# A change to a kernel

A Trainium2 kernel in raw Bass. Each change is traced through the code before it is run; then its result is given, and at the end why.

## The inputs

From the reference program:

~~~python
kernel_name = 'mk_gnn_ffn_d1_gnn_r8_648e0a'
~~~

The reference program's inputs, by name, type and shape:

~~~text
x: float32 [6250, 256]
src: int32 [106250]
dst: int32 [106250]
L0_gnn_Wq: float32 [256, 25]
L0_gnn_bq: float32 [25]
L0_gnn_Wk: float32 [256, 25]
L0_gnn_bk: float32 [25]
L0_ffn_gamma: float32 [256]
L0_ffn_beta: float32 [256]
L0_ffn_Wr: float32 [256, 8]
L0_ffn_br: float32 [8]
L0_ffn_W1: float32 [8, 256, 512]
L0_ffn_b1: float32 [8, 512]
L0_ffn_W2: float32 [8, 512, 256]
L0_ffn_b2: float32 [8, 256]
~~~

## The kernel

This version passes the check below. Parts that the changes do not touch are left out, as marked.

~~~python
import concourse.bass as bass
from concourse import mybir
from contextlib import ExitStack
F32 = mybir.dt.float32
BF16 = mybir.dt.bfloat16
I32 = mybir.dt.int32
I16 = mybir.dt.int16
U32 = mybir.dt.uint32
ALU = mybir.AluOpType
ACT = mybir.ActivationFunctionType
X_AXIS = mybir.AxisListType.X
XY_AXIS = mybir.AxisListType.XY
AT_LEAST = "sem-ge"
P = 128
N = 6250
D = 256
S = 25
E_IN = 106250
NE = 8
H = 512
EPS = 1e-5
NT = -(-N // P)
LAST = N - (NT - 1) * P
CH = 7
NCH = NT // CH
CHROWS = CH * P
NULL_T = NT
NTX = NT + 1
PAD_DST = NT * P - 1
G = 4
GE = G * P
NG = -(-E_IN // GE)
GP = NG // 2
FULLP = E_IN // (2 * GE)
RESTE = E_IN - FULLP * 2 * GE
BAND = P // G
ROW = D + 1 + S
W1COLS = D + 1
# ... lines 39 to 44 stand in the diff
BIG = 1e30
DK = 5.0
CAP = 6528
ST = 256
MROW = D + 4
XE_ROWS = NE * CAP
OUT_ROWS = N + ST
def build(nc, x, src, dst, Wq, bq, Wk, bk, gamma, beta, Wr, br, W1, b1, W2, b2, out):
    ctx = ExitStack()
    with ctx:
        def sb(name, shape, dt=F32):
            return ctx.enter_context(nc.sbuf_tensor(name, shape, dt))
        def sem(name):
            return ctx.enter_context(nc.semaphore(name))
        ctx.enter_context(nc.allow_non_contiguous_dma(reason="small columns of weights"))
# ... lines 60 to 66 stand in the diff
        dstcol = sb("dstcol", [P, NG, G])
        ident = sb("ident", [P, P])
        pen = sb("pen", [P, P], BF16)
        tri = sb("tri", [P, P], BF16)
        ones = sb("ones", [P, P])
        ones_b = sb("ones_b", [P, P], BF16)
        iota8 = sb("iota8", [P, NE])
        ecap = sb("ecap", [P, NE])
        tok = sb("tok", [P, NT])
        itemidx = sb("itemidx", [P, ICOLS])
# ... lines 77 to 83 stand in the diff
        brb = sb("brb", [P, NE])
        wrg = sb("wrg", [P, 2, NE])
        lbias = sb("lbias", [P, NE])
        betas = sb("betas", [P, 2, P])
        gcol = sb("gcol", [P, 2])
        bcol = sb("bcol", [P, 2])
# ... lines 90 to 95 stand in the diff
        w2s = arena_b[:, 2048:4096].rearrange("p (e c d) -> p e c d", e=2, c=4)
        b2b = arena_b[:, 4096:6144].rearrange("p (e d) -> p e d", e=NE)
        b1c = arena_b[:, 6144:6144 + 4 * NE]
        xrows = arena_b[:, 6400:6400 + 2 * MROW].rearrange("p (k r) -> p k r", k=2)
        xT = arena_b[:, 7000:7512].rearrange("p (c n) -> p c n", c=2)
        hT = arena_b[:, 7600:8624].rearrange("p (m n) -> p m n", m=4)
# ... lines 102 to 113 stand in the diff
        xnT = arena_a[:, 7300:7300 + 2 * D].rearrange("p (b c n) -> p b c n", b=2, c=2)
        xlT = sb("xlT", [P, 2, 2, P])
        st = sb("st", [P, 2, CH, 6])
        mv = sb("mv", [P, 2, CH, 2])
        lnv = sb("lnv", [P, 2, CH])
        rstd = sb("rstd", [P, 2, CH])
        gmax = sb("gmax", [P, 2])
        gmin = sb("gmin", [P, 2])
        ghl = sb("ghl", [P, 2, 2], I32)
# ... lines 123 to 129 left out
        diag = sb("diag", [P, 4, GP])
# ... lines 131 to 162 left out
        cnt_i = sb("cnt_i", [1, NE], I32)
        nst_i = sb("nst_i", [1, NE], I32)
# ... lines 165 to 167 left out
        eend = sb("eend", [1, NE + 1], I32)
# ... lines 169 to 171 left out
        wtok = sb("wtok", [P, 2])
        tokB = sb("tokB", [P, 2], I32)
        b1e = sb("b1e", [P, 4])
        ps = ctx.enter_context(nc.psum_tensor("pb", [P, 8 * 512], F32))
        pb = [ps[:, i * 512:(i + 1) * 512] for i in range(8)]
# ... lines 177 to 192 stand in the diff
        s_qs = sem("s_qs"); s_qt = sem("s_qt"); s_qTs = sem("s_qTs"); s_kts = sem("s_kts"); s_mask = sem("s_mask")
        s_sc = sem("s_sc"); s_mx = sem("s_mx"); s_mn = sem("s_mn"); s_nb = sem("s_nb"); s_md = sem("s_md")
        s_ms = sem("s_ms"); s_p = sem("s_p"); s_al = sem("s_al"); s_pt = sem("s_pt"); s_pts = sem("s_pts")
        s_pv = sem("s_pv"); s_acc = sem("s_acc")
        tk_v = sem("tk_v"); tk_a = sem("tk_a"); tk_p = sem("tk_p"); tk_g = sem("tk_g"); tk_s = sem("tk_s")
        a_x = [sem(f"a_x{i}") for i in range(2)]
        a_o = [sem(f"a_o{i}") for i in range(2)]
        a_v = sem("a_v"); a_wr = sem("a_wr"); a_lb = sem("a_lb"); a_x2 = sem("a_x2"); a_rl = sem("a_rl")
        a_st = sem("a_st"); a_mv = sem("a_mv"); a_ln = sem("a_ln"); a_rs = sem("a_rs")
        a_xn = sem("a_xn"); a_tp = sem("a_tp"); a_ev = sem("a_ev"); a_lg = sem("a_lg"); a_df = sem("a_df")
        a_ex = sem("a_ex"); a_as = sem("a_as"); a_pos = sem("a_pos"); a_slot = sem("a_slot")
        a_sc = [sem(f"a_sc{i}") for i in range(2)]
        a_cnt = sem("a_cnt"); a_tail = sem("a_tail")
        b_w = [sem(f"b_w{i}") for i in range(2)]
        b_c = sem("b_c"); b_v = sem("b_v"); b_rl = sem("b_rl"); b_eq = sem("b_eq"); b_ws = sem("b_ws")
        b_tl = sem("b_tl"); b_tok = sem("b_tok"); b_b1 = sem("b_b1"); b_xt = sem("b_xt"); b_xe = sem("b_xe")
        b_h = sem("b_h"); b_g = sem("b_g"); b_y = sem("b_y"); b_meta = sem("b_meta")
        b_ys = sem("b_ys"); b_yb = sem("b_yb"); b_sc = [sem(f"b_sc{i}") for i in range(2)]
# ... lines 211 to 230 left out
        def last_quad(eng):
            return eng.value_load(incl_i[0:1, NG + 1:NG + 2], min_val=NG // 4 - 1, max_val=NG * NT // 4)
        def counter(eng, k):
            known = {}
            def number(j):
                if j not in known:
                    known[j] = 4 * k + j if isinstance(k, int) else eng.to_reg(k * 4 + j)
                return known[j]
            return number
        def expert_ends(eng, e):
            lo = eng.value_load(eend[0:1, bass.ds(e, 1)], min_val=0, max_val=NE * 25)
            hi = eng.value_load(eend[0:1, bass.ds(e + 1, 1)], min_val=1, max_val=NE * 25)
            return lo, hi
        def x_tiles(ap, lo, n):
# ... lines 245 to 276 stand in the diff
                sp.sem_inc(xg_free, 1)
                sp.dma_start(idx[:, (v + AHEAD) % ISLOTS, :], srccol[:, bass.ds(g + AHEAD, 1), :].rearrange("p o g -> p (o g)"))\
                    .then_inc(s_idx[(v + AHEAD) % ISLOTS], 16)
            def load_x(c, b, last=False):
                if not last:
                    sp.dma_start(xr[:, b, :, :], x_tiles(x, c * CHROWS, CH)).then_inc(a_x[b], 16)
                else:
                    sp.dma_start(xr[:, b, 0:CH - 1, :], x_tiles(x, c * CHROWS, CH - 1)).then_inc(a_x[b], 16)
                    sp.dma_start(xr[0:LAST, b, CH - 1, :], x[(NT - 1) * P:N, :]).then_inc(a_x[b], 16)
            sp.wait_ge(s_m0, 1)
            load_x(0, 0)
            load_x(1, 1)
            with sp.Fori(0, NG // ISLOTS - 1) as k:
# ... lines 290 to 292 left out
            sp.wait_ge(s_acc, n_items + 2)
# ... lines 294 to 332 left out
            with sp.Fori(0, NE) as e:
                lo, hi = expert_ends(sp, e)
                first = sp.snap(e * CAP - lo * ST)
                with sp.Fori(lo, hi) as i:
# ... lines 337 to 340 left out
                    sp.dma_start(xrows[:, :, :], xe_dram[bass.ds(row, ST), :]
                                 .rearrange("(k p) r -> p k r", p=P)).then_inc(b_rl, 16)
            hi = sp.value_load(eend[0:1, NE:NE + 1], min_val=1, max_val=NE * 25)
            sp.wait_ge(b_xt, hi)
            sp.wait_ge(b_meta, hi)
            sp.sem_inc(tk_s, 1)
            sp.dma_start(xrows[:, :, :], xe_dram[0:ST, :].rearrange("(k p) r -> p k r", p=P)).then_inc(b_rl, 16)
            sp.wait_ge(b_rl, hi * 16 + 16)
            sp.sem_inc(tk_s, 1)
            for k in range(2):
                sp.wait_ge(b_sc[k], hi * 16 + 16)
                sp.sem_inc(tk_s, 1)
        @block.gpsimd
# ... lines 354 to 359 stand in the diff
            cst(g.memset(ones_b[:, :], 1.0))
            cst(g.memset(tri[:, :], 1.0))
            cst(g.memset(vmask[:, :], 1.0))
            cst(g.memset(tail[:, :, :], 0.0))
            g.wait_ge(s_cst, 7)
            g.affine_select(out=ident[:, :], in_=ident[:, :], compare_op=ALU.not_equal, fill=1.0, base=0,
                            pattern=[[-1, P]], channel_multiplier=1).then_inc(s_id, 1)
            g.affine_select(out=pen[:, :], in_=pen[:, :], compare_op=ALU.not_equal, fill=-BIG, base=0,
                            pattern=[[-1, P]], channel_multiplier=1).then_inc(s_id, 1)
            g.affine_select(out=tri[:, :], in_=tri[:, :], compare_op=ALU.is_gt, fill=0.0, base=0,
                            pattern=[[1, P]], channel_multiplier=-1).then_inc(s_id, 1)
            g.affine_select(out=vmask[:, :], in_=vmask[:, :], compare_op=ALU.is_ge, fill=0.0, base=LAST - 1,
                            pattern=[[0, 1]], channel_multiplier=-1).then_inc(s_id, 1)
            g.iota(tail[:, :, D:D + 1], [[P, 2]], base=N, channel_multiplier=1,
                   allow_small_or_imprecise_dtypes=True).then_inc(s_id, 1)
            g.memset(tail[:, :, D + 3:D + 4], -1.0).then_inc(s_id, 1)
            g.iota(itemidx[:, :], [[P, ICOLS]], base=0, channel_multiplier=1,
                   allow_small_or_imprecise_dtypes=True).then_inc(s_id, 1)
            g.iota(iota8[:, :], [[1, NE]], base=0, channel_multiplier=0,
                   allow_small_or_imprecise_dtypes=True).then_inc(s_id, 1)
            g.iota(ecap[:, :], [[CAP, NE]], base=0, channel_multiplier=0,
                   allow_small_or_imprecise_dtypes=True).then_inc(s_id, 1)
            g.iota(tok[:, :], [[P, NT]], base=0, channel_multiplier=1,
                   allow_small_or_imprecise_dtypes=True).then_inc(s_id, 1)
            g.memset(acc[:, NULL_T, :], 0.0).then_inc(s_id, 1)
            g.memset(m_all[:, NULL_T:NTX], 0.0).then_inc(s_id, 1)
            g.iota(iota_p[:, :], [[1, P]], base=0, channel_multiplier=0,
# ... lines 387 to 403 stand in the diff
                slot = v % XSLOTS
                g.wait_ge(s_idx[v], 16 * (k + 1))
                g.wait_ge(xg_free, gr + 1)
                g.sem_inc(tk_g, 1)
                for j in range(G):
                    g.indirect_dma_start(
                        out=xg[:, slot * G + j, :], out_offset=None, in_=rows_dram[:, :],
                        in_offset=bass.IndirectOffsetOnAxis(ap=idx[:, v, j:j + 1], axis=0)).then_inc(s_g[slot], 16)
                if not first:
                    landed = ISLOTS // XSLOTS * k + (v - 1) // XSLOTS + 1
                    g.wait_ge(s_g[(v - 1) % XSLOTS], 16 * G * landed)
# ... lines 415 to 450 left out
            def add_rows(e):
                lo, hi = expert_ends(g, e)
                for k in range(2):
                    g.wait_ge(b_sc[k], lo * 16 + 16)
                    g.sem_inc(tk_g, 1)
                with g.Fori(lo, hi) as i:
                    for k in range(2):
                        g.wait_ge(b_yb, i * 2 + k + 1)
                        g.sem_inc(tk_g, 1)
                        g.indirect_dma_start(
                            out=out[:, :], in_=ybuf[:, k, :], in_offset=None,
                            out_offset=bass.IndirectOffsetOnAxis(ap=tokB[:, k:k + 1], axis=0),
                            compute_op=ALU.add).then_inc(b_sc[k], 16)
            add_rows(0)
            with g.Fori(0, NE // 2 - 1) as k:
                for b in range(2):
                    load_w(2 * k + 2 + b, b)
                    add_rows(2 * k + 1 + b)
# ... lines 469 to 491 stand in the diff
            v.wait_ge(s_rawf, 2)
            dg = rawf[0:GP, 1, :].rearrange("p (h n) -> p h n", h=2)
            v.tensor_reduce(gmin[0:GP, :], dg, axis=X_AXIS, op=ALU.min).then_inc(s_eng0, 1)
            v.tensor_reduce(gmax[0:GP, :], dg, axis=X_AXIS, op=ALU.max).then_inc(s_eng0, 1)
            v.wait_ge(s_eng0, 2)
            v.tensor_copy(ghl[0:GP, 0, :], gmax[0:GP, :]).then_inc(s_eng0, 1)
            v.tensor_copy(ghl[0:GP, 1, :], gmin[0:GP, :]).then_inc(s_eng0, 1)
            v.wait_ge(s_eng0, 4)
            v.tensor_scalar(ghl[0:GP, :, :], ghl[0:GP, :, :], 7, None, ALU.arith_shift_right).then_inc(s_eng0, 1)
            v.wait_ge(s_eng0, 5)
            v.tensor_copy(ghf[0:GP, 1, :], ghl[0:GP, 1, :]).then_inc(s_eng0, 1)
            v.tensor_tensor(ghf[0:GP, 0, :], ghl[0:GP, 0, :], ghl[0:GP, 1, :], ALU.subtract).then_inc(s_eng0, 1)
            v.wait_ge(s_eng0, 7)
            v.tensor_scalar(ghf[0:GP, 0, :], ghf[0:GP, 0, :], 1.0, None, ALU.add).then_inc(s_grp, 1)
            v.wait_ge(s_grp, 1)
            v.wait_ge(s_id, 12)
            for k in range(2):
# ... lines 509 to 562 stand in the diff
            v.tensor_tensor(basef[:, :], incl[:, :], cntb[:, 0, :], ALU.subtract).then_inc(s_eng0, 1)
            v.tensor_copy(incl_i[:, 0:NG], incl[0:1, :]).then_inc(s_eng0, 1)
            for o, more in ((NG, 3), (NG + 2, P + 5)):
                v.tensor_scalar(incl_i[:, o:o + 1], incl[0:1, NG - 1:NG], float(more), None, ALU.add).then_inc(s_ci, 1)
            v.wait_ge(s_ci, 2)
# ... lines 568 to 570 left out
            v.tensor_scalar(incl_i[:, NG + 1:NG + 2], incl_i[:, NG:NG + 1], -1.0, None, ALU.add).then_inc(s_ci, 1)
            v.wait_ge(s_eng0, 10)
            v.tensor_tensor(delta[:, :], cntb[:, 1, :], basef[:, :], ALU.subtract).then_inc(s_eng0, 1)
            v.wait_ge(s_eng0, 11)
            v.tensor_scalar(stepw[:, 0:1], delta[:, 0:1], 1.0, float(TBITS), ALU.mult, ALU.add).then_inc(s_eng0, 1)
            v.tensor_tensor(stepw[:, 1:NG], delta[:, 1:NG], delta[:, 0:NG - 1], ALU.subtract).then_inc(s_eng0, 1)
            v.wait_ge(s_eng0, 13)
            v.tensor_scalar(stepw[:, 1:NG], stepw[:, 1:NG], float(TBITS), None, ALU.add).then_inc(s_eng0, 1)
            v.wait_ge(s_eng0, 14)
# ... lines 580 to 582 left out
            with v.Fori(0, columns) as c:
                free = v.to_reg(c + 1)
                v.scalar_tensor_tensor(out=gsel[:, :], in0=basef[:, :], scalar=col(itemidx, c), in1=stepw[:, :],
                                       op0=ALU.is_le, op1=ALU.mult, accum_out=col(icode, c))\
                    .wait_op(s_gs, free, AT_LEAST).then_inc(s_gs, 1)
            v.wait_ge(s_gs, columns + 1)
            v.sem_inc(tk_v, 1)
            v.tensor_tensor(icode[:, :], icode[:, :], itemidx[:, :], ALU.add).then_inc(s_eng0, 1)
            v.tensor_scalar(ivalid[:, :], itemidx[:, :], incl[:, NG - 1:NG], None, ALU.is_lt).then_inc(s_eng0, 1)
            null = float(NULL_T + TBITS * (NG - 1))
            v.wait_ge(s_eng0, 16)
# ... lines 594 to 614 stand in the diff
                for j in range(G):
                    ins = v.tensor_scalar(mask[:, i % 2, j, :], iota_p[:, :], first_node[:, bass.ds(t, 1)],
# ... lines 617 to 623 stand in the diff
                v.wait_ge(s_sc, done)
                v.tensor_reduce(mx[:, :], score_banks[:, :, :], axis=XY_AXIS, op=ALU.max).then_inc(s_mx, 1)
                v.tensor_tensor(mnew[:, :], m_all[:, bass.ds(tile(i), 1)], mx[:, :], ALU.max)\
                    .wait_op(s_mx, done, AT_LEAST).then_inc(s_mn, 1)
                v.wait_ge(s_mn, done)
                v.tensor_scalar(nbias[:, i % 2:i % 2 + 1], mnew[:, :], -1.0 / DK, None, ALU.mult).then_inc(s_nb, 1)
            def keep_maximum(i, t, before, done):
                m = m_all[:, bass.ds(t, 1)]
                ins = v.tensor_tensor(mdiff[:, i % 2:i % 2 + 1], m, mnew[:, :], ALU.subtract)
                if before is not None:
                    ins.wait_op(s_al, before, AT_LEAST)
                ins.then_inc(s_md, 1)
                v.tensor_tensor(m, m, mnew[:, :], ALU.max).wait_op(s_md, done, AT_LEAST).then_inc(s_ms, 1)
            def quad(k):
                cnt = counter(v, k)
                tile, group, _ = item_reader(v, k)
                for i in range(4):
                    first = isinstance(k, int) and i == 0
# ... lines 642 to 782 left out
            def finish(e, i):
# ... lines 784 to 794 left out
                for k in range(2):
                    ins = v.tensor_tensor(ysum[:, k, :], pb[3 + k][:, 0:D],
                                          b2b[:, bass.ds(e, 1), :].rearrange("p o d -> p (o d)"), ALU.add)
                    if k == 0:
                        ins.wait_op(b_y, one, AT_LEAST)
                    ins.then_inc(b_ys, 1)
                for k in range(2):
# ... lines 802 to 804 left out
                    v.tensor_scalar(ybuf[:, k, :], ysum[:, k, :], wsel[:, k:k + 1], None, ALU.mult).then_inc(b_yb, 1)
            v.wait_ge(a_tail, 16 * (3 + NE + 2 * NE))
            meta(16)
            with v.Fori(0, NE) as e:
                lo, hi = expert_ends(v, e)
                with v.Fori(lo, hi) as i:
                    finish(e, i)
# ... lines 812 to 818 stand in the diff
                         (bqk[:, S:2 * S], bk.partition_broadcast(P)),
                         (wr[:, :, :], Wr.rearrange("(c p) e -> p c e", p=P)),
                         (brb[:, :], br.partition_broadcast(P)),
# ... lines 822 to 871 stand in the diff
                a.wait_ge(xg_ready, ready)
                a.sem_inc(tk_a, 1)
                nc.scalar.copy(qs[:, :, 0:S], xg[:, bass.ds(slot, G), W1COLS:ROW]).then_inc(s_qs, 1)
            def copy_qT(ahead):
                a.wait_ge(s_qt, ahead)
                nc.scalar.copy(qT[:, :], pb[0][:, 0:P]).then_inc(s_qTs, 1)
            def exponentials(i, done):
                a.wait_ge(s_nb, done)
                nc.scalar.activation(prob[:, :].rearrange("p (j n) -> p j n", j=G),
                                     score_banks[:, :, :], ACT.Exp, bias=nbias[:, i % 2:i % 2 + 1],
                                     scale=1.0 / DK).then_inc(s_p, 1)
            def scale_and_copy(i, done):
# ... lines 884 to 887 left out
                nc.scalar.copy(probT[:, i % 2, :], pb[2][:, :]).then_inc(s_pts, 1)
# ... lines 889 to 934 left out
            def xT_copy(ready):
                a.wait_ge(b_xt, ready)
                for h in range(2):
                    nc.scalar.activation(xT[:, h, :], pb[0][:, h * ST:(h + 1) * ST], ACT.Identity,
                                         bias=bcol[:, h:h + 1], scale=gcol[:, h:h + 1]).then_inc(b_xe, 1)
            xT_copy(1)
            with a.Fori(0, NE) as e:
                lo, hi = expert_ends(a, e)
                a.wait_ge(b_g, lo * 4)
                a.sem_inc(tk_a, 1)
                nc.scalar.copy(b1e[:, :], b1c[:, bass.ds(e * 4, 4)]).then_inc(b_b1, 1)
                a.wait_ge(b_b1, e + 1)
                a.sem_inc(tk_a, 1)
                with a.Fori(lo, hi) as i:
                    rows_ready = [a.to_reg(i * 4 + m + 1) for m in range(4)]
                    ready = a.to_reg(i + 2)
                    for m in range(4):
                        a.wait_ge(b_h, rows_ready[m])
                        nc.scalar.activation(hT[:, m, :], hidden_bank[m][:, 0:ST], ACT.Gelu,
                                             bias=b1e[:, m:m + 1]).then_inc(b_g, 1)
                    xT_copy(ready)
        @block.tensor
# ... lines 957 to 964 stand in the diff
                for k in range(2):
                    for j in range(G):
                        last = nc.tensor.transpose(pb[6 + k][:, j * GP:(j + 1) * GP],
                                                   rawf[0:GP, k, (h * G + j) * P:(h * G + j + 1) * P], ident[0:GP, 0:GP])
# ... lines 969 to 1016 stand in the diff
            def scores(i, done, taken=None):
                pe.wait_ge(s_mask, done)
                if taken is not None:
                    pe.wait_ge(s_p, taken)
                for j in range(G):
                    mm(score_banks[:, j, :], mask[:, i % 2, j, :], pen[:, :], start=True, stop=False)
                pe.wait_ge(s_kts, done)
                pe.wait_ge(s_qTs, done)
                for j in range(G):
                    band = slice(j * BAND, j * BAND + S)
                    last = mm(score_banks[:, j, :], kts[band, :], qT[band, :], start=False, stop=True)
# ... lines 1028 to 1043 left out
            def quad(k):
                cnt = counter(pe, k)
                _, _, slot = item_reader(pe, k)
                for i in range(4):
                    first = isinstance(k, int) and i == 0
                    scores(i + 1, cnt(i + 2), cnt(i + 1))
                    if not first:
                        before, made = slot(i - 1), cnt(i)
# ... lines 1052 to 1112 left out
            def expert(e, b, k):
                lo, hi = expert_ends(pe, e)
                pe.wait_ge(b_w[b], 32 * (k + 1))
                pe.sem_inc(tk_p, 1)
                with pe.Fori(lo, hi) as i:
# ... lines 1118 to 1121 left out
                    for m in range(4):
                        for c in range(2):
                            last = mm(hidden_bank[m][:, 0:ST],
                                      w1s[:, b, c, m * P:(m + 1) * P], xT[:, c, :], start=c == 0, stop=c == 1,
                                      skip_group_check=True)
# ... lines 1127 to 1155 left out
~~~

## The check

Each version is built for the chip and then run in the instruction-level simulator with its race detector on. The run must end, and the outputs must be finite and agree with the reference within bounds. A version can fail by a data race, a semaphore race, a deadlock, NaN or inf, wrong values, a read of memory that it has not written, or a refusal by the build. The simulator fills memory that was never written with NaN and refuses most reads of bytes that still belong to an earlier tile.

## Change 1, to the kernel above

~~~diff
--- before.py
+++ after.py
@@ -39,6 +39,7 @@
 XSLOTS = 8
 ISLOTS = 8
 AHEAD = 8
+ITEMS_AFTER = 4
 ICOLS = 80
 ITEMS = P * ICOLS
 TBITS = 64
@@ -60,7 +61,7 @@
         rows_dram = nc.dram_tensor("rows_dram", (NT * P, ROW), F32, kind="Internal").ap()
         item_dram = nc.dram_tensor("item_dram", (ITEMS,), I16, kind="Internal").ap()
         xe_dram = nc.dram_tensor("xe_dram", (XE_ROWS, MROW), F32, kind="Internal").ap()
-        acc = sb("acc", [P, NTX, W1COLS])
+        acc = sb("acc", [P, NTX, ROW])
         m_all = sb("m_all", [P, NTX])
         item_row = sb("item_row", [1, ITEMS], I16)
         srccol = sb("srccol", [P, NG, G], I32)
@@ -77,7 +78,6 @@
         vmask = sb("vmask", [P, 1])
         tail = sb("tail", [P, 2, MROW])
         wqk = sb("wqk", [P, 2, 2 * S])
-        wk4 = sb("wk4", [P, 2, G, BAND])
         bqk = sb("bqk", [P, 2 * S])
         bkcol = sb("bkcol", [P, 1])
         wr = sb("wr", [P, 2, NE])
@@ -90,6 +90,8 @@
         epsc = sb("epsc", [P, 2])
         arena_b = sb("arena_b", [P, 9816])
         kT = arena_b[:, 0:NTX * P]
+        k4 = arena_b[:, NTX * P:NTX * P + 2 * CH * P].rearrange("p (b u j s) -> p b u j s", b=2, u=CH, j=G)
+        krow = arena_b[:, 8200:8200 + NT * S].rearrange("p (t s) -> p t s", t=NT)
         iota_p = sb("iota_p", [P, P])
         first_node = sb("first_node", [P, NTX])
         w1s = arena_b[:, 0:2048].rearrange("p (e c h) -> p e c h", e=2, c=2)
@@ -102,12 +104,9 @@
         ybuf = arena_b[:, 8700:9212].rearrange("p (k d) -> p k d", k=2)
         ysum = arena_b[:, 9300:9812].rearrange("p (k d) -> p k d", k=2)
         arena_a = sb("arena_a", [P, 12750])
-        xlr = arena_a[:, 0:2 * CH * W1COLS].rearrange("p (b u d) -> p b u d", b=2, u=CH)
-        prod = arena_a[:, 3600:3600 + NT * S].rearrange("p (t s) -> p t s", t=NT)
-        qk_all = arena_a[:, 4900:4900 + NT * 2 * S].rearrange("p (t s) -> p t s", t=NT)
-        q_all = arena_a[:, 7400:7400 + NT * S].rearrange("p (t s) -> p t s", t=NT)
-        rawf = arena_a[:, 8650:8650 + 2048].rearrange("p (k n) -> p k n", k=2)
-        raw_i = arena_a[:, 10700:10700 + 2048].bitcast(I32).rearrange("p (k n) -> p k n", k=2)
+        qz = arena_a[:, 0:NT * S].rearrange("p (t s) -> p t s", t=NT)
+        rawf = arena_a[:, 1300:1300 + 2048].rearrange("p (k n) -> p k n", k=2)
+        raw_i = arena_a[:, 3400:3400 + 2048].bitcast(I32).rearrange("p (k n) -> p k n", k=2)
         xg = arena_a[:, 0:XSLOTS * G * ROW].rearrange("p (n r) -> p n r", r=ROW)
         xr = arena_a[:, 9100:9100 + 2 * CH * D].rearrange("p (b u d) -> p b u d", b=2, u=CH)
         rows = arena_a[:, 3600:3600 + 2 * CH * MROW].rearrange("p (b u r) -> p b u r", b=2, u=CH)
@@ -177,16 +176,16 @@
         score_banks = ps[:, 4 * 512:8 * 512].rearrange("p (j n) -> p j n", j=G)[:, :, 0:P]
         sums_bank = [pb[3], pb[1]]
         hidden_bank = [pb[1], pb[2], pb[5], pb[6]]
-        s_cst = sem("s_cst"); s_zero = sem("s_zero"); s_wl = sem("s_wl"); s_x = sem("s_x")
-        s_xf = [sem(f"s_xf{i}") for i in range(2)]; s_edge = sem("s_edge")
+        s_cst = sem("s_cst"); s_zero = sem("s_zero"); s_wl = sem("s_wl")
+        s_x = [sem(f"s_x{i}") for i in range(NCH)]; s_edge = sem("s_edge")
         s_id = sem("s_id"); s_iota = sem("s_iota"); s_grpd = sem("s_grpd"); s_gs = sem("s_gs")
         s_ci = sem("s_ci"); s_rawf = sem("s_rawf"); s_et = sem("s_et"); s_ec = sem("s_ec")
         s_eng0 = sem("s_eng0")
         s_v0 = sem("s_v0"); s_grp = sem("s_grp"); s_grpb = sem("s_grpb"); s_iw = sem("s_iw"); s_ir = sem("s_ir")
         s_st = sem("s_st"); s_mv = sem("s_mv"); s_ln = sem("s_ln"); s_rs = sem("s_rs"); s_xl = sem("s_xl")
-        s_accw = sem("s_accw"); s_tp = sem("s_tp"); s_ev = sem("s_ev"); s_qk = sem("s_qk"); s_kt = sem("s_kt")
+        s_tp = sem("s_tp"); s_kr = sem("s_kr"); s_kb = sem("s_kb"); s_k4 = sem("s_k4"); s_e2 = sem("s_e2"); s_t1 = sem("s_t1"); s_t2 = sem("s_t2"); s_ev = sem("s_ev"); s_qk = sem("s_qk"); s_kt = sem("s_kt")
         s_qks = sem("s_qks"); s_q = sem("s_q"); s_m0 = sem("s_m0"); s_rw = sem("s_rw"); s_code = sem("s_code")
-        s_it = sem("s_it"); s_wz = sem("s_wz")
+        s_it = sem("s_it")
         s_idx = [sem(f"s_idx{i}") for i in range(ISLOTS)]
         s_g = [sem(f"s_g{i}") for i in range(XSLOTS)]
         xg_free = sem("xg_free"); xg_ready = sem("xg_ready")
@@ -245,32 +244,27 @@
             return ap[bass.ds(lo, n * P), :].rearrange("(t p) d -> p t d", p=P)
         @block.sync
         def _(sp):
-            sp.wait_ge(s_zero, 3)
-            for k, e in enumerate((src, dst)):
-                sp.dma_start(raw_i[0:FULLP, k, :],
-                             e[0:FULLP * 2 * GE].rearrange("(p n) -> p n", p=FULLP)).then_inc(s_edge, 16)
-                sp.dma_start(raw_i[FULLP:FULLP + 1, k, 0:RESTE],
-                             e[FULLP * 2 * GE:E_IN].rearrange("(p n) -> p n", p=1)).then_inc(s_edge, 16)
             for c in range(NCH - 1):
-                sp.dma_start(acc[:, c * CH:(c + 1) * CH, 0:D], x_tiles(x, c * CHROWS, CH)).then_inc(s_xf[c] if c < 2 else s_x, 16)
-            sp.dma_start(acc[:, NT - CH:NT - 1, 0:D], x_tiles(x, (NT - CH) * P, CH - 1)).then_inc(s_x, 16)
-            sp.dma_start(acc[0:LAST, NT - 1, 0:D], x[(NT - 1) * P:N, :]).then_inc(s_x, 16)
+                sp.dma_start(acc[:, c * CH:(c + 1) * CH, 0:D], x_tiles(x, c * CHROWS, CH)).then_inc(s_x[c], 16)
+            sp.wait_ge(s_zero, 1)
+            sp.dma_start(acc[:, NT - CH:NT - 1, 0:D], x_tiles(x, (NT - CH) * P, CH - 1)).then_inc(s_x[NCH - 1], 16)
+            sp.dma_start(acc[0:LAST, NT - 1, 0:D], x[(NT - 1) * P:N, :]).then_inc(s_x[NCH - 1], 16)
+            def store_rows(c):
+                sp.wait_ge(s_q, c + 1)
+                sp.dma_start(x_tiles(rows_dram, c * CHROWS, CH), acc[:, c * CH:(c + 1) * CH, :]).then_inc(s_rw, 16)
+            for c in range(2):
+                store_rows(c)
             sp.wait_ge(s_ec, 4)
             for v in range(AHEAD):
                 sp.dma_start(idx[:, v, :], srccol[:, v, :]).then_inc(s_idx[v], 16)
-            with sp.Fori(0, NCH - 1) as c:
-                sp.wait_ge(s_accw, c + 3)
-                sp.dma_start(rows_dram[bass.ds(c * CHROWS, CHROWS), 0:W1COLS].rearrange("(t p) d -> p t d", p=P),
-                             acc[:, bass.ds(c * CH, CH), :]).then_inc(s_rw, 16)
+            for c in range(2, ITEMS_AFTER):
+                store_rows(c)
             sp.wait_ge(s_code, 1)
             sp.dma_start(item_dram.rearrange("(c p) -> c p", p=P), ilist[:, :]).then_inc(s_iw, 16)
             sp.wait_ge(s_iw, 16)
             sp.dma_start(item_row[:, :], item_dram.rearrange("(o n) -> o n", o=1)).then_inc(s_ir, 16)
-            sp.wait_ge(s_accw, 2 + NCH)
-            sp.dma_start(rows_dram[(NT - CH) * P:NT * P, 0:W1COLS].rearrange("(t p) d -> p t d", p=P),
-                         acc[:, NT - CH:NT, :]).then_inc(s_rw, 16)
-            sp.wait_ge(s_q, 1)
-            sp.dma_start(rows_dram[:, W1COLS:ROW].rearrange("(t p) s -> p t s", p=P), q_all[:, :, :]).then_inc(s_rw, 16)
+            for c in range(ITEMS_AFTER, NCH):
+                store_rows(c)
             def give_back(g, v):
                 done = sp.value_load(incl_i[0:1, bass.ds(g, 1)], min_val=1, max_val=NG * NT)
                 sp.wait_ge(s_pv, done)
@@ -354,6 +348,12 @@
         def _(g):
             def cst(ins):
                 ins.then_inc(s_cst, 1)
+            g.wait_ge(s_zero, 3)
+            for k, e in enumerate((src, dst)):
+                g.dma_start(raw_i[0:FULLP, k, :],
+                            e[0:FULLP * 2 * GE].rearrange("(p n) -> p n", p=FULLP)).then_inc(s_edge, 16)
+                g.dma_start(raw_i[FULLP:FULLP + 1, k, 0:RESTE],
+                            e[FULLP * 2 * GE:E_IN].rearrange("(p n) -> p n", p=1)).then_inc(s_edge, 16)
             cst(g.memset(ident[:, :], 0.0))
             cst(g.memset(pen[:, :], 0.0))
             cst(g.memset(ones[:, :], 1.0))
@@ -387,17 +387,7 @@
                    allow_small_or_imprecise_dtypes=True).then_inc(s_iota, 1)
             g.iota(first_node[:, :], [[P, NTX]], base=0, channel_multiplier=0,
                    allow_small_or_imprecise_dtypes=True).then_inc(s_iota, 1)
-            g.sem_inc(s_accw, 2)
-            def keep(c, b):
-                g.wait_ge(s_xl, CH * (c + 1))
-                g.sem_inc(tk_g, 1)
-                g.tensor_copy(acc[:, bass.ds(c * CH, CH), :], xlr[:, b, :, :]).then_inc(s_accw, 1)
-            with g.Fori(0, NCH // 2) as k:
-                for b in range(2):
-                    keep(2 * k + b, b)
-            keep(NCH - 1, 0)
-            g.wait_ge(s_rw, 16 * (NCH + 1))
-            g.wait_ge(s_m0, 1)
+            g.wait_ge(s_rw, 16 * NCH)
             g.sem_inc(xg_free, XSLOTS)
             def gather(k, v, first=False):
                 gr = k * ISLOTS + v
@@ -469,23 +459,53 @@
             add_rows(NE - 1)
         @block.vector
         def _(v):
-            v.memset(acc[96:P, NT - 1, 0:D], 0.0).then_inc(s_zero, 1)
             v.memset(raw_i[96:P, 0, :], 0).then_inc(s_zero, 1)
             v.memset(raw_i[96:P, 1, :], PAD_DST).then_inc(s_zero, 1)
+            v.memset(acc[96:P, NT - 1, 0:D], 0.0).then_inc(s_zero, 1)
+            v.memset(acc[:, 0:NT, D:W1COLS], 1.0).then_inc(s_v0, 1)
+            v.memset(k4[:, :, :, :, S:BAND], 0.0).then_inc(s_v0, 1)
+            v.memset(bkcol[:, :], 0.0).then_inc(s_v0, 1)
             v.memset(qs[:, :, :], 0.0).then_inc(s_v0, 1)
-            v.memset(xlr[:, :, :, D:W1COLS], 1.0).then_inc(s_v0, 1)
             v.memset(epsc[:, 0:1], EPS).then_inc(s_v0, 1)
             v.memset(epsc[:, 1:2], EPS * EPS).then_inc(s_v0, 1)
             v.memset(zero8[:, :], 0.0).then_inc(s_v0, 1)
             v.memset(asg[:, :, :], 0.0).then_inc(s_v0, 1)
             v.memset(eend[:, :], 0).then_inc(s_v0, 1)
-            v.sem_inc(s_qks, 2)
-            v.sem_inc(s_acc, 2)
             v.memset(stepw[:, :], 0.0).then_inc(s_v0, 1)
             v.memset(icode[:, :], 0.0).then_inc(s_v0, 1)
-            v.memset(wk4[:, :, :, :], 0.0).then_inc(s_wz, 1)
-            v.memset(bkcol[:, :], 0.0).then_inc(s_wz, 1)
-            v.memset(kT[:, NT * P:NTX * P], 0.0).then_inc(s_wz, 1)
+            v.memset(kT[:, NT * P:NTX * P], 0.0).then_inc(s_v0, 1)
+            v.sem_inc(s_acc, 2)
+            def statistics_0(c):
+                v.wait_ge(s_x[c], 32 if c == NCH - 1 else 16)
+                for u in range(CH):
+                    v.bn_stats(st[:, c % 2, u, :], acc[:, c * CH + u, 0:D]).then_inc(s_st, 1)
+                v.wait_ge(s_st, CH * (c + 1))
+                for u in range(CH):
+                    v.bn_aggr(mv[:, c % 2, u, :], st[:, c % 2, u, :]).then_inc(s_mv, 1)
+                v.wait_ge(s_mv, CH * (c + 1))
+            def normalise_0(c):
+                v.wait_ge(s_rs, c + 1)
+                for u in range(CH):
+                    t = c * CH + u
+                    v.tensor_scalar(acc[:, t, 0:D], acc[:, t, 0:D], mv[:, c % 2, u, 0:1], rstd[:, c % 2, u:u + 1],
+                                    ALU.subtract, ALU.mult).then_inc(s_xl, 1)
+            def add_biases(c):
+                made = pb[2 + c % 2][:, 0:CH * 2 * S].rearrange("p (u s) -> p u s", u=CH)
+                v.wait_ge(s_qk, CH * (c + 1))
+                v.tensor_tensor(qz[:, c * CH:(c + 1) * CH, :], made[:, :, 0:S],
+                                bqk[:, 0:S].unsqueeze(1).to_broadcast([P, CH, S]), ALU.add).then_inc(s_qks, 1)
+                v.tensor_tensor(krow[:, c * CH:(c + 1) * CH, :], made[:, :, S:2 * S],
+                                bqk[:, S:2 * S].unsqueeze(1).to_broadcast([P, CH, S]), ALU.add).then_inc(s_kr, 1)
+            def tanh_0(c):
+                z = qz[:, c * CH:(c + 1) * CH, :]
+                v.wait_ge(s_e2, c + 1)
+                v.tensor_scalar(z, z, BIG, 1.0, ALU.min, ALU.add).then_inc(s_t1, 1)
+                v.wait_ge(s_t1, c + 1)
+                v.reciprocal(z, z).then_inc(s_t2, 1)
+                v.wait_ge(s_t2, c + 1)
+                v.tensor_scalar(acc[:, c * CH:(c + 1) * CH, W1COLS:ROW], z, -2.0, 1.0, ALU.mult, ALU.add).then_inc(s_q, 1)
+            statistics_0(0)
+            normalise_0(0)
             v.wait_ge(s_edge, 64)
             for k in range(2):
                 v.tensor_copy(rawf[0:GP, k, :], raw_i[0:GP, k, :]).then_inc(s_rawf, 1)
@@ -509,54 +529,21 @@
                 for h in range(2):
                     v.tensor_scalar(diag[0:GP, 2 * k + h, :], ident[0:GP, 0:GP], ghf[0:GP, k, h:h + 1], None, ALU.mult)\
                         .then_inc(s_grpd, 1)
-            v.wait_ge(s_zero, 3)
-            def node_tile(t):
-                return acc[:, bass.ds(t, 1), 0:D].rearrange("p o d -> p (o d)")
-            def statistics_0(c, b):
-                for u in range(CH):
-                    v.bn_stats(st[:, b, u, :], node_tile(c * CH + u)).then_inc(s_st, 1)
-                v.wait_ge(s_st, CH * (c + 1))
-                v.sem_inc(tk_v, 1)
-                for u in range(CH):
-                    v.bn_aggr(mv[:, b, u, :], st[:, b, u, :]).then_inc(s_mv, 1)
-            def normalise_0(c, b):
-                v.wait_ge(s_tp, CH * (c + 1))
-                v.sem_inc(tk_v, 1)
-                v.wait_ge(s_accw, c + 1)
-                v.sem_inc(tk_v, 1)
-                v.wait_ge(s_rs, c + 1)
-                v.sem_inc(tk_v, 1)
-                for u in range(CH):
-                    v.tensor_scalar(xlr[:, b, u, 0:D], node_tile(c * CH + u), mv[:, b, u, 0:1], rstd[:, b, u:u + 1],
-                                    ALU.subtract, ALU.mult).then_inc(s_xl, 1)
-            def add_biases(c, b):
-                made = CH * c + CH if isinstance(c, int) else v.to_reg(c * CH + CH)
-                v.tensor_tensor(qk_all[:, bass.ds(c * CH, CH), :],
-                                pb[2 + b][:, 0:CH * 2 * S].rearrange("p (u s) -> p u s", u=CH),
-                                bqk[:, :].unsqueeze(1).to_broadcast([P, CH, 2 * S]), ALU.add)\
-                    .wait_op(s_qk, made, AT_LEAST).then_inc(s_qks, 1)
-            v.wait_ge(s_xf[0], 16)
-            statistics_0(0, 0)
-            v.wait_ge(s_xf[1], 16)
-            statistics_0(1, 1)
-            normalise_0(0, 0)
+            statistics_0(1)
+            normalise_0(1)
             v.wait_ge(s_grpb, 1)
-            v.wait_ge(s_v0, 9)
+            v.wait_ge(s_v0, 12)
             for k in range(2):
                 v.tensor_copy(cntb[:, k, :].rearrange("p (q h) -> p h q", h=2),
-                              pb[3][:, k * 2 * GP:(k + 1) * 2 * GP].rearrange("p (h q) -> p h q", h=2)).then_inc(s_grpd, 1)
-            v.wait_ge(s_wl, 16 * 16)
-            with v.Fori(0, NCH // 2 - 1) as k:
-                for b in range(2):
-                    c = 2 * k + b
-                    normalise_0(c + 1, 1 - b)
-                    v.wait_ge(s_x, 16 * (NCH - 1))
-                    v.sem_inc(tk_v, 1)
-                    statistics_0(c + 2, b)
-                    add_biases(c, b)
-            normalise_0(NCH - 2, 1)
-            statistics_0(NCH - 1, 0)
-            add_biases(NCH - 3, 0)
+                              pb[5][:, k * 2 * GP:(k + 1) * 2 * GP].rearrange("p (h q) -> p h q", h=2)).then_inc(s_grpd, 1)
+            v.wait_ge(s_wl, 16 * 12)
+            statistics_0(2)
+            add_biases(0)
+            normalise_0(2)
+            statistics_0(3)
+            tanh_0(0)
+            add_biases(1)
+            normalise_0(3)
             v.wait_ge(s_grpd, 6)
             v.tensor_tensor_scan(incl[:, :], cntb[:, 0, :], stepw[:, :], 0.0, ALU.add, ALU.add).then_inc(s_eng0, 1)
             v.wait_ge(s_eng0, 8)
@@ -594,21 +581,29 @@
             v.tensor_scalar(icode[:, :], icode[:, :], -float(TBITS) - null, None, ALU.add).then_inc(s_eng0, 1)
             v.wait_ge(s_eng0, 17)
             v.tensor_tensor(icode[:, :], icode[:, :], ivalid[:, :], ALU.mult).then_inc(s_eng0, 1)
-            normalise_0(NCH - 1, 0)
-            add_biases(NCH - 2, 1)
+            statistics_0(4)
+            tanh_0(1)
+            add_biases(2)
+            normalise_0(4)
             v.wait_ge(s_it, 1)
             v.tensor_scalar(ilist[:, :], pb[6][0:ICOLS, 0:P], null, None, ALU.add).then_inc(s_code, 1)
-            add_biases(NCH - 1, 0)
-            v.wait_ge(s_q, 1)
-            v.wait_ge(s_qks, 2 + NCH)
-            v.tensor_tensor(prod[:, :, :], q_all[:, :, :], qk_all[:, :, S:2 * S], ALU.mult).then_inc(s_eng0, 1)
+            for c in range(5, NCH):
+                statistics_0(c)
+                tanh_0(c - 3)
+                add_biases(c - 2)
+                normalise_0(c)
+            add_biases(NCH - 2)
+            tanh_0(NCH - 3)
+            add_biases(NCH - 1)
+            tanh_0(NCH - 2)
+            tanh_0(NCH - 1)
+            v.wait_ge(s_kr, NCH)
+            v.wait_ge(s_q, NCH)
+            v.tensor_tensor(krow[:, :, :], krow[:, :, :], acc[:, 0:NT, W1COLS:ROW], ALU.mult).then_inc(s_eng0, 1)
             v.wait_ge(s_eng0, 19)
-            v.wait_ge(s_accw, 2 + NCH)
-            v.wait_ge(s_kt, 2 + 2 * NCH)
             v.wait_ge(s_ir, 16)
             v.wait_ge(s_iota, 2)
-            v.wait_ge(s_id, 12)
-            v.tensor_reduce(m_all[:, 0:NT], prod[:, :, :], axis=X_AXIS, op=ALU.add).then_inc(s_m0, 1)
+            v.tensor_reduce(m_all[:, 0:NT], krow[:, :, :], axis=X_AXIS, op=ALU.add).then_inc(s_m0, 1)
             v.wait_ge(s_m0, 1)
             def edge_mask(i, t, gr):
                 node = dstcol[:, bass.ds(gr, 1), :].rearrange("p o j -> p (o j)")
@@ -617,7 +612,7 @@
                                           node[:, j:j + 1], ALU.add, ALU.not_equal)
                 ins.then_inc(s_mask, 1)
             def add_sums(i, t, done):
-                a = acc[:, bass.ds(t, 1), :].rearrange("p o d -> p (o d)")
+                a = acc[:, bass.ds(t, 1), 0:W1COLS].rearrange("p o d -> p (o d)")
                 v.scalar_tensor_tensor(out=a, in0=a, scalar=alpha[:, i % 2:i % 2 + 1], in1=sums_bank[i % 2][:, 0:W1COLS],
                                        op0=ALU.mult, op1=ALU.add).wait_op(s_pv, done, AT_LEAST).then_inc(s_acc, 1)
             def maximum(i, tile, done):
@@ -812,7 +807,6 @@
         @block.scalar
         def _(a):
             a.preload_act_table_set("natural_log_exp_and_others")
-            a.sem_inc(s_kt, 2)
             for o, i in ((wqk[:, :, 0:S], Wq.rearrange("(c p) s -> p c s", p=P)),
                          (wqk[:, :, S:2 * S], Wk.rearrange("(c p) s -> p c s", p=P)),
                          (bqk[:, 0:S], bq.partition_broadcast(P)),
@@ -822,50 +816,61 @@
                          (gcol[:, :], gamma.rearrange("(c p) -> p c", p=P)),
                          (bcol[:, :], beta.rearrange("(c p) -> p c", p=P))):
                 a.dma_start(o, i).then_inc(s_wl, 16)
-            a.wait_ge(s_wz, 3)
+            a.wait_ge(s_v0, 12)
             for j in range(G):
-                a.dma_start(wk4[:, :, j, 0:S], Wk.rearrange("(c p) s -> p c s", p=P)).then_inc(s_wl, 16)
                 a.dma_start(bkcol[j * BAND:j * BAND + S, :], bk.rearrange("(s o) -> s o", o=1)).then_inc(s_wl, 16)
-            a.wait_ge(s_wl, 16 * 16)
-            a.wait_ge(s_v0, 9)
-            def inverse_std(c, b):
+            a.wait_ge(s_wl, 16 * 12)
+            def inverse_std(c):
                 a.wait_ge(s_mv, CH * (c + 1))
-                nc.scalar.activation(lnv[:, b, :], mv[:, b, :, 1], ACT.Ln, bias=epsc[:, 0:1]).then_inc(s_ln, 1)
+                nc.scalar.activation(lnv[:, c % 2, :], mv[:, c % 2, :, 1], ACT.Ln, bias=epsc[:, 0:1]).then_inc(s_ln, 1)
                 a.wait_ge(s_ln, c + 1)
-                nc.scalar.activation(rstd[:, b, :], lnv[:, b, :], ACT.Exp, scale=-0.5).then_inc(s_rs, 1)
-            def copy_keys(c, lo, n, bank):
-                a.wait_ge(s_qk, CH * c + lo + n)
-                a.sem_inc(tk_a, 1)
-                nc.scalar.activation(kT[:, bass.ds((c * CH + lo) * P, n * P)], bank[:, 0:n * P], ACT.Identity,
-                                     bias=bkcol[:, :]).then_inc(s_kt, 1)
-            def chunk_0(c, b, first=False, last=False):
-                for u in range(CH):
-                    a.wait_ge(s_tp, 2 * CH + c * CH + u + 1)
-                    nc.scalar.copy(xlT[:, (7 * b + u) % 2, :, :].rearrange("p c n -> p (c n)"),
-                                   pb[(7 * b + u) % 2][:, 0:D]).then_inc(s_ev, 1)
-                    if u == 1 and not first:
-                        copy_keys(c - 1, 4, CH - 4, pb[5])
-                    if u == 1 and not last:
-                        inverse_std(c + 1, 1 - b)
-                    if u == CH - 2:
-                        copy_keys(c, 0, 4, pb[4])
+                nc.scalar.activation(rstd[:, c % 2, :], lnv[:, c % 2, :], ACT.Exp, scale=-0.5).then_inc(s_rs, 1)
+            def exp_0(c):
+                z = qz[:, c * CH:(c + 1) * CH, :]
+                a.wait_ge(s_qks, c + 1)
+                nc.scalar.activation(z, z, ACT.Exp, scale=2.0).then_inc(s_e2, 1)
+            def bands_0(c):
+                a.wait_ge(s_kr, c + 1)
+                if c >= 2:
+                    a.wait_ge(s_kb, CH * (c - 1))
+                nc.scalar.copy(k4[:, c % 2, :, :, 0:S],
+                               pb[2 + c % 2][:, 0:CH * 2 * S].rearrange("p (u s) -> p u s", u=CH)[:, :, S:2 * S]
+                               .unsqueeze(2).to_broadcast([P, CH, G, S])).then_inc(s_k4, 1)
+            def copy_keys(c):
+                for o, n, bank in ((0, 4, pb[4]), (4, CH - 4, pb[5])):
+                    a.wait_ge(s_kb, CH * c + o + n)
+                    nc.scalar.activation(kT[:, (c * CH + o) * P:(c * CH + o + n) * P], bank[:, 0:n * P], ACT.Identity,
+                                         bias=bkcol[:, :]).then_inc(s_kt, 1)
+            def chunk_0(c):
+                for u in range(CH):
+                    t = c * CH + u
+                    a.wait_ge(s_tp, t + 1)
+                    if t >= 2:
+                        a.wait_ge(s_qk, t - 1)
+                    nc.scalar.copy(xlT[:, t % 2, :, :].rearrange("p c n -> p (c n)"), pb[t % 2][:, 0:D]).then_inc(s_ev, 1)
+                    if u == 0 and c + 1 < NCH:
+                        inverse_std(c + 1)
+                    if u == 1 and c >= 1:
+                        bands_0(c - 1)
+                    if u == 3 and c >= 1:
+                        exp_0(c - 1)
+                    if u == 5 and c >= 2:
+                        copy_keys(c - 2)
+            inverse_std(0)
+            chunk_0(0)
             for h in range(2):
                 for k, o in ((0, srccol), (1, dstcol)):
                     a.wait_ge(s_et, 2 * h + k + 1)
                     nc.scalar.copy(o[:, h:NG:2, :].rearrange("p q j -> p j q"),
                                    pb[6 + k][:, 0:G * GP].rearrange("p (j q) -> p j q", j=G)).then_inc(s_ec, 1)
-            inverse_std(0, 0)
-            chunk_0(0, 0, first=True)
-            with a.Fori(0, NCH // 2 - 1) as k:
-                for b in (1, 0):
-                    chunk_0(2 * k + 2 - b, b)
-            chunk_0(NCH - 2, 1)
-            chunk_0(NCH - 1, 0, last=True)
-            copy_keys(NCH - 1, 4, CH - 4, pb[5])
-            a.wait_ge(s_qks, 2 + NCH)
-            nc.scalar.activation(q_all[:, :, :], qk_all[:, :, 0:S], ACT.Tanh).then_inc(s_q, 1)
+            for c in range(1, NCH):
+                chunk_0(c)
+            bands_0(NCH - 1)
+            exp_0(NCH - 1)
+            copy_keys(NCH - 2)
+            copy_keys(NCH - 1)
             a.wait_ge(s_m0, 1)
-            a.wait_ge(s_kt, 2 + 2 * NCH)
+            a.wait_ge(s_kt, 2 * NCH)
             def copy_k(t):
                 nc.scalar.copy(kts[:, :], kT[:, bass.ds(t * P, P)]).then_inc(s_kts, 1)
             def copy_q(ready, slot):
@@ -957,8 +962,40 @@
         def _(pe):
             mm = nc.tensor.matmul
             pe.wait_ge(s_id, 12)
+            def transposes_0(t):
+                pe.wait_ge(s_xl, t + 1)
+                if t >= 2:
+                    pe.wait_ge(s_ev, t - 1)
+                for h in range(2):
+                    last = nc.tensor.transpose(pb[t % 2][:, h * P:(h + 1) * P], acc[:, t, h * P:(h + 1) * P], ident[:, :])
+                last.then_inc(s_tp, 1)
+            def products_0(t):
+                c, u = t // CH, t % CH
+                if u == 0 and c >= 2:
+                    pe.wait_ge(s_qks, c - 1)
+                    pe.wait_ge(s_kr, c - 1)
+                    pe.wait_ge(s_k4, c - 1)
+                pe.wait_ge(s_ev, t + 1)
+                for h in range(2):
+                    last = mm(pb[2 + c % 2][:, u * 2 * S:(u + 1) * 2 * S], xlT[:, t % 2, h, :], wqk[:, h, :],
+                              start=h == 0, stop=h == 1, skip_group_check=True)
+                last.then_inc(s_qk, 1)
+            def keys_0(c):
+                pe.wait_ge(s_k4, c + 1)
+                if c:
+                    pe.wait_ge(s_kt, 2 * c)
+                for u in range(CH):
+                    bank = pb[4][:, u * P:(u + 1) * P] if u < 4 else pb[5][:, (u - 4) * P:(u - 3) * P]
+                    nc.tensor.transpose(bank, k4[:, c % 2, u, :, :].rearrange("p j s -> p (j s)"), ident[:, :])                        .then_inc(s_kb, 1)
+            def chunk_0(c):
+                transposes_0(c * CH)
+                for u in range(CH):
+                    if u + 1 < CH:
+                        transposes_0(c * CH + u + 1)
+                    products_0(c * CH + u)
+            pe.wait_ge(s_wl, 16 * 12)
+            chunk_0(0)
             pe.wait_ge(s_rawf, 2)
-            pe.sem_inc(s_tp, 2 * CH)
             for h in range(2):
                 if h:
                     pe.wait_ge(s_ec, 2)
@@ -969,48 +1006,23 @@
                     last.then_inc(s_et, 1)
             pe.wait_ge(s_grpd, 4)
             for k in range(4):
-                last = mm(pb[3][:, k * GP:(k + 1) * GP], ones[0:GP, :], diag[0:GP, k, :], start=True, stop=True,
+                last = mm(pb[5][:, k * GP:(k + 1) * GP], ones[0:GP, :], diag[0:GP, k, :], start=True, stop=True,
                           skip_group_check=True)
             last.then_inc(s_grpb, 1)
-            pe.wait_ge(s_wl, 16 * 16)
-            def transposes_0(c, b, u):
-                pe.wait_ge(s_xl, c * CH + u + 1)
-                for h in range(2):
-                    last = nc.tensor.transpose(pb[(7 * b + u) % 2][:, h * P:(h + 1) * P], xlr[:, b, u, h * P:(h + 1) * P],
-                                               ident[:, :])
-                last.then_inc(s_tp, 1)
-            def products_0(c, b, u):
-                w = (7 * b + u) % 2
-                keys = pb[4][:, u * P:(u + 1) * P] if u < 4 else pb[5][:, (u - 4) * P:(u - 3) * P]
-                pe.wait_ge(s_ev, c * CH + u + 1)
-                for h in range(2):
-                    mm(pb[2 + b][:, u * 2 * S:(u + 1) * 2 * S], xlT[:, w, h, :], wqk[:, h, :], start=h == 0, stop=h == 1,
-                       skip_group_check=True)
-                for h in range(2):
-                    last = mm(keys, wk4[:, h, :, :].rearrange("p j s -> p (j s)"), xlT[:, w, h, :], start=h == 0, stop=h == 1,
-                              skip_group_check=True)
-                last.then_inc(s_qk, 1)
-            def chunk_0(c, b):
-                transposes_0(c, b, 0)
-                transposes_0(c, b, 1)
-                pe.wait_ge(s_qks, c + 1)
-                pe.sem_inc(tk_p, 1)
-                pe.wait_ge(s_kt, c * 2 + 1)
-                pe.sem_inc(tk_p, 1)
-                for u in range(CH):
-                    if u == 4:
-                        pe.wait_ge(s_kt, c * 2 + 2)
-                        pe.sem_inc(tk_p, 1)
-                    products_0(c, b, u)
-                    if u + 2 < CH:
-                        transposes_0(c, b, u + 2)
-            with pe.Fori(0, NCH // 2) as k:
-                for b in range(2):
-                    chunk_0(2 * k + b, b)
+            for c in range(1, 4):
+                chunk_0(c)
+                if c == 1:
+                    pe.wait_ge(s_grpd, 6)
+                if c >= 2:
+                    keys_0(c - 2)
             pe.wait_ge(s_eng0, 18)
             pe.wait_ge(s_ec, 4)
             nc.tensor.transpose(pb[6][0:ICOLS, 0:P], icode[:, :], ident[:, :]).then_inc(s_it, 1)
-            chunk_0(NCH - 1, 0)
+            for c in range(4, NCH):
+                chunk_0(c)
+                keys_0(c - 2)
+            for c in range(NCH - 2, NCH):
+                keys_0(c)
             def q_transposes(ahead):
                 pe.wait_ge(s_qs, ahead)
                 nc.tensor.transpose(pb[0][:, 0:P], qs[:, :, :].rearrange("p j s -> p (j s)"), ident[:, :]).then_inc(s_qt, 1)
~~~

### Trace

**Step 1. Hunks in order.**
- Constants: `ITEMS_AFTER = 4`.
- `acc` widens from 257 to 282 columns; `wk4` goes.
- `arena_b` gains `k4` and `krow`. `arena_a` drops `xlr`, `prod`, `qk_all`, `q_all`, gains `qz`, and moves `rawf` and `raw_i`.
- Semaphores: `s_x` becomes seven; `s_accw`, `s_wz`, `s_xf` go; `s_kr`, `s_kb`, `s_k4`, `s_e2`, `s_t1`, `s_t2` come.
- Sync: x loads first, `sp.wait_ge(s_zero, 1)`, whole-row stores per chunk.
- Gpsimd: edge loads after `s_zero` 3; `keep` goes; ahead of the gathers the `s_m0` wait goes and the `s_rw` wait stays.
- Vector: memsets reordered, in-place normalise, `add_biases` into `qz`/`krow`, `tanh_0`, counts read from pb[5], maximum from `krow`.
- Scalar: `s_v0` 12, `s_wl` 12*16, `exp_0`, `bands_0`, `copy_keys(c-2)` in `chunk_0`.
- PE: static chunks, keys by transposing `k4`, count matmuls in pb[5].

**Step 2. Layout.** NT = 49, NTX = 50. In `arena_b`, `kT` is 0:6400, `k4` is 6400:8192, and `krow` is 8200:9425, inside 9816. In `arena_a`, `qz` is 0:1225, `rawf` 1300:3348, `raw_i` 3400:5448, all disjoint. `acc` adds 50*25*4 = 5000 bytes per partition and `wk4` returns 1024, so the growth is 3976. Many allocations are left out, so the total cannot be formed.

**Step 3. Initial counts.** `s_v0` is incremented by the memsets of acc ones, k4, bkcol, qs, epsc twice, zero8, asg, eend, stepw, icode and kT: 12, as waited. `s_wl` has eight listed loads plus four bkcol loads: 12 times 16. `bkcol` is cleared before its loads by the `s_v0` wait. These counts agree.

**Step 4. Who protects the last x tile?** LAST = 6250 - 48*128 = 106. The DMA `acc[0:LAST, NT - 1, 0:D]` writes partitions 0 to 105 of tile 48. The vector `memset(acc[96:P, NT - 1, 0:D], 0.0)` writes partitions 96 to 127 of the same columns. Partitions 96 to 105 are written by both.

The sync queue issues six chunk loads, executes `sp.wait_ge(s_zero, 1)`, then issues the two last loads. The vector queue increments `s_zero` first from `raw_i[96:P, 0, :]`, second from `raw_i[96:P, 1, :]`, third from the acc memset. A value of 1 therefore says only that the first raw_i memset is finished.

Does another wait cover the acc memset? The six earlier DMAs have no wait. `s_x[6]` orders later readers, not this writer. Nothing else stands on the sync queue before the load. In the old code the wait was for 3, after all three memsets. The third memset and the tail DMA are now two unordered writes of 10 partitions by 256 columns. If the DMA lands first, ten nodes of x become zero. This is a data race.

The raw_i memsets have 1024 elements each, so the first increment comes well before the third memset ends. The window is real rather than nominal.

**Step 5. Edge loads.** Gpsimd waits for `s_zero` 3 before writing `raw_i`, and all three increments are needed for that value. The vector waits for `s_edge` 64, which is four DMAs of 16. Ordered.

**Step 6. Statistics and normalise.** For chunk 0, bn_stats reads acc after `s_x[0]` 16, bn_aggr follows `s_st` 7, and the scalar makes rstd after `s_mv` 7. The in-place write waits for `s_rs` 1. Chunk 6 waits for 32, both of its DMAs. `mv` of chunk c is rewritten in chunk c+2 behind `normalise_0(c)` and `s_rs`. This part holds.

**Step 7. Banks.** Counts go to pb[5]. The vector copies raise `s_grpd` from 4 to 6, and PE waits for 6 after chunk 1, before `keys_0(0)` writes pb[5]. In pb[2]/pb[3] `bands_0(c)` reads after `s_kr` c+1, so the scalar read follows both vector reads, and PE reuses the bank in chunk c+2 only after `s_qks`, `s_kr` and `s_k4` reach c+1. No collision is found there.

**Step 8. Can the key pipeline advance?** Chunk 0 on the scalar has no key copy. Chunk 1 does `bands_0(0)` and `exp_0(0)`, whose needs come from the products of chunk 0. Chunk 2 on the scalar: at u = 5, t = 19, `s_ev` reaches 20, then `copy_keys(0)` waits for `s_kb` 4. The only source is PE `keys_0(0)`, written after `chunk_0(2)` in `for c in range(1, 4)`. PE `chunk_0(2)` ends with `products_0(20)`, which waits for `s_ev` 21. That increment is the scalar's u = 6 copy, behind the blocked wait. The scalar waits for PE and PE for the scalar: a deadlock in the third chunk on any schedule that gets there. Vector progress does not release it.

**Step 9. Stores and gathers.** `store_rows(c)` waits for `s_q` c+1; `tanh_0(c)` writes the last 25 columns after `exp_0(c)`, which follows the products and so `s_xl`. The gathers overwrite `qz`, `rawf` and `raw_i` after `s_rw` 112. The last store needs `s_q` 7, the last read of `qz`, and the sync queue passed `s_ec` 4 for the edge transposes. The dropped `s_m0` wait is harmless, because the maximum now reads `krow` in `arena_b`.

**Step 10. Weighing.** Two faults stand. The unordered pair on acc tile 48 is met in the first few microseconds, when the tail DMA issues behind a wait that the first memset satisfies. The circular wait between `copy_keys(0)` and `products_0(20)` also occurs on every schedule, but only after two chunks of statistics, transposes and products. A detector that reports at the access should stop on acc first; the forecast is a data race, with the deadlock as the alternative should the race go unreported.

Verdict before the run: it fails with a data race (chance of passing: 2 in 100).

### Result

The version failed with a data race.

~~~text
RaceCondition: Single-core race (core 0)
WRITE(acc) without proper synchronization with prior op WRITE(acc) which is DVE instruction #3, but this WRITE is only synchronized with DVE instructions through #1. The current op is SDMA packets on HWDGE queue of SP (qSPDynamicHW) engines 0,1 (#7 on engine 0).
Prior Instruction I-1287 : DVE Memset out=[dt.float32@acc_set+1367136:[[14100, 32], [1, 256]]] mode=Const constant=0  update:S[s_zero]++1
Current Instruction I-60 :  SP DMACopy out=[dt.float32@acc_set+13536:[[14100, 106], [1, 256]]] in=[dt.float32@in_x_dram_set+1572864:[[256, 106], [1, 256]]] queue=qSPDynamicHW mode=Copy oob_is_err=True cce_op=AluOpType.bypass single_packet=False ant_dge_precooked=True  update:S[s_x6]+=16
~~~

## Trying a fix

Step 4 found this: DVE instruction #3 is the `acc` memset, the third `s_zero` increment; I-60 is the 106-partition tail load, ordered only through #1 by the wait for 1. Step 8's circular wait on `s_kb` hides behind it and is mended too.

~~~diff
--- before.py
+++ after.py
@@ -247,5 +247,5 @@
             for c in range(NCH - 1):
                 sp.dma_start(acc[:, c * CH:(c + 1) * CH, 0:D], x_tiles(x, c * CHROWS, CH)).then_inc(s_x[c], 16)
-            sp.wait_ge(s_zero, 1)
+            sp.wait_ge(s_zero, 3)
             sp.dma_start(acc[:, NT - CH:NT - 1, 0:D], x_tiles(x, (NT - CH) * P, CH - 1)).then_inc(s_x[NCH - 1], 16)
             sp.dma_start(acc[0:LAST, NT - 1, 0:D], x[(NT - 1) * P:N, :]).then_inc(s_x[NCH - 1], 16)
@@ -855,5 +855,5 @@
                     if u == 3 and c >= 1:
                         exp_0(c - 1)
-                    if u == 5 and c >= 2:
+                    if u == CH - 1 and c >= 2:
                         copy_keys(c - 2)
             inverse_std(0)
~~~

A count of 3 includes the `acc` memset, which waits for no load. With `copy_keys(c - 2)` after the u = 6 copy, `s_ev` reaches 21 in chunk 2, so `products_0(20)` and then `keys_0(0)` can run; later chunks repeat that order, and `s_kt` and `s_kb` keep their totals. The remaining risk is a fault in later phases or left-out lines, which no run has reached yet. A pass is likely. Chance of passing: 83 in 100.

The patched version passed the check.

The run confirms that the two edits together pass the simulator check; the patched version was not run on a chip. Neither edit was tested alone, so the hang that the second one mends was never observed. The patch cures the race, and it gives up the start of the tail loads after the first memset. The key copy now follows the u = 6 copy. By the code, moving `keys_0(c - 2)` before `chunk_0(c)` on the tensor queue would break the circle too.

## Why change 1 failed

The rule comes from the message: a second write of the same bytes must be ordered after the first, here by waiting for a count that includes it. Before the change, `sp.wait_ge(s_zero, 3)` stood ahead of every x load and covered all three memsets, whatever their order.

A chip could give wrong values too: by the code, nothing holds the memset before the load, and data that lands first in partitions 96 to 105 would be zeroed. How often that happens is not run.

The trace in hindsight. The forecast before the first run was right, and Step 4 decided it.

Step 8's second fault recounts correctly, but the failing run stopped earlier, so this hang was not run.

Step 2 left the space total open, as allocations are left out; the failing version was built and run, and the patched version passed, which settles it.

To carry over. When a change reorders instructions that share one counting semaphore, or lowers the value waited for, list the increments in their new order and check that the value, or another wait on the path, still covers every earlier writer of the bytes touched next, and every earlier reader of bytes written next, overlapping partitions included.
